# A change to a kernel

A Trainium2 kernel in Tile for eight cores. Each change is traced through the code before it is run; then its result is given, and at the end why.

## The inputs

From the reference program:

~~~python
kernel_name = 'mk_flamingo_gated_d1_seqx_r4_7b8cae'
~~~

The reference program's inputs, by name, type and shape, before any split over the cores:

~~~text
x: bfloat16 [4, 512, 512]
ctx_1024: bfloat16 [4, 512, 256]
g_xattn: bfloat16 [1]
g_ffn: bfloat16 [1]
L0_xattn_Wq: bfloat16 [128, 256]
L0_xattn_bq: bfloat16 [128]
L0_xattn_Wk: bfloat16 [128, 256]
L0_xattn_bk: bfloat16 [128]
L0_ffn_weight: bfloat16 [512, 512]
L0_ffn_gamma: bfloat16 [512]
L0_ffn_beta: bfloat16 [512]
L0_ffn_ln_weight: bfloat16 [512]
L0_ffn_ln_bias: bfloat16 [512]
~~~

## The kernel

This version passes the check below.

~~~python
import concourse.bass as bass
import concourse.tile as tile
from concourse import mybir
from concourse.libnrt import PhysicalAddress
from concourse.masks import make_identity
from concourse.replica_groups import logical_to_physical_core_id
from concourse.kernels.custom_comms.operand import get_peer_info
F32 = mybir.dt.float32
BF = mybir.dt.bfloat16
ACT = mybir.ActivationFunctionType
ALU = mybir.AluOpType
AX = mybir.AxisListType
P = 128
def input_shard_spec():
    return {
        "x": (("core_a", "core_b"), "hbm", None),
        "ctx_1024": (("core_a", "core_b"), None, None),
    }
def kernel(tc, ins, outs):
    nc = tc.nc
    x = ins["x"]
    ctx = ins["ctx_1024"]
    W = ins["L0_ffn_weight"]
    out = outs[0]
    from contextlib import ExitStack
    with ExitStack() as es:
        sb = es.enter_context(tc.sbuf_pool(name="sb", bufs=1))
        ps = es.enter_context(tc.psum_pool(name="ps", bufs=8))
        def pst(dt=F32, shape=None):
            return ps.tile(shape or [P, 512], dt, name="pt", tag="pt")
        ctx_sb = sb.tile([P, 4, 256], BF, name="ctx_sb")
        wq_sb = sb.tile([P, 256], BF, name="wq_sb")
        wk_sb = sb.tile([P, 256], BF, name="wk_sb")
        x_sb = sb.tile([P, 2, 512], BF, name="x_sb")
        w_sb = sb.tile([P, 4, 512], BF, name="w_sb")
        bq_sb = sb.tile([P, 1], BF, name="bq_sb")
        bk_sb = sb.tile([P, 1], BF, name="bk_sb")
        gam = sb.tile([P, 4], BF, name="gam")
        bet = sb.tile([P, 4], BF, name="bet")
        lnw_bc = sb.tile([P, 512], BF, name="lnw_bc")
        lnb_bc = sb.tile([P, 512], BF, name="lnb_bc")
        g2 = sb.tile([P, 2], BF, name="g2")
        nc.sync.dma_start(out=ctx_sb[:], in_=ctx[0].rearrange("(p j) c -> p j c", j=4))
        nc.scalar.dma_start(out=wq_sb[:], in_=ins["L0_xattn_Wq"][:, :])
        nc.scalar.dma_start(out=wk_sb[:], in_=ins["L0_xattn_Wk"][:, :])
        nc.sync.dma_start(out=x_sb[:], in_=x[0].rearrange("(p j) c -> p j c", j=2))
        nc.scalar.dma_start(out=bq_sb[:], in_=ins["L0_xattn_bq"][:].rearrange("(p o) -> p o", o=1))
        nc.scalar.dma_start(out=bk_sb[:], in_=ins["L0_xattn_bk"][:].rearrange("(p o) -> p o", o=1))
        nc.gpsimd.dma_start(out=g2[:, 0:1], in_=ins["g_xattn"][:].partition_broadcast(P))
        nc.gpsimd.dma_start(out=g2[:, 1:2], in_=ins["g_ffn"][:].partition_broadcast(P))
        nc.sync.dma_start(out=w_sb[:], in_=W.rearrange("(p j) k -> p j k", j=4))
        nc.gpsimd.dma_start(out=gam[:], in_=ins["L0_ffn_gamma"][:].rearrange("(p j) -> p j", j=4))
        nc.gpsimd.dma_start(out=bet[:], in_=ins["L0_ffn_beta"][:].rearrange("(p j) -> p j", j=4))
        nc.sync.dma_start(out=lnw_bc[:], in_=ins["L0_ffn_ln_weight"][:].partition_broadcast(P))
        nc.sync.dma_start(out=lnb_bc[:], in_=ins["L0_ffn_ln_bias"][:].partition_broadcast(P))
        ident = sb.tile([P, P], BF, name="ident")
        make_identity(nc, ident[:])
        ones_row = sb.tile([1, P], BF, name="ones_row")
        nc.gpsimd.memset(ones_row[:], 1.0)
        mhalf = sb.tile([P, 2], F32, name="mhalf")
        nc.gpsimd.memset(mhalf[:], -0.5)
        tg = sb.tile([P, 2], F32, name="tg")
        nc.scalar.activation(out=tg[:], in_=g2[:], func=ACT.Tanh)
        wT = sb.tile([P, 4, P], BF, name="wT")
        pw = pst(BF, [P, 4, P])
        for i, w in enumerate((wq_sb, wk_sb)):
            for c in range(2):
                nc.tensor.transpose(pw[:, 2 * i + c, :], w[:, c * P : (c + 1) * P], ident[:])
        nc.vector.tensor_copy(wT[:], pw[:])
        ctxT = sb.tile([P, 2, 4, P], BF, name="ctxT")
        for c in range(2):
            pc = pst(BF, [P, 4, P])
            for j in range(4):
                nc.tensor.transpose(pc[:, j, :], ctx_sb[:, j, c * P : (c + 1) * P], ident[:])
            nc.vector.tensor_copy(ctxT[:, c], pc[:])
        qT = sb.tile([P, 512], BF, name="qT")
        kT = sb.tile([P, 512], BF, name="kT")
        for i, (dst, b) in enumerate(((qT, bq_sb), (kT, bk_sb))):
            pq = pst()
            for c in range(2):
                nc.tensor.matmul(pq[:], lhsT=wT[:, 2 * i + c, :], rhs=ctxT[:, c], start=c == 0, stop=c == 1)
            nc.vector.tensor_scalar(out=dst[:], in0=pq[:], scalar1=b[:, 0:1], scalar2=None, op0=ALU.add)
        p_sb = sb.tile([P, 4, 512], BF, name="p_sb")
        nmax = sb.tile([P, 4], F32, name="nmax")
        ssum = sb.tile([P, 4], F32, name="ssum")
        rsum = sb.tile([P, 4], F32, name="rsum")
        diag = sb.tile([P, 4, P], BF, name="diag")
        for i in range(4):
            pe = pst()
            nc.tensor.matmul(pe[:], lhsT=qT[:, i * P : (i + 1) * P], rhs=kT[:], start=True, stop=True)
            nc.vector.tensor_reduce(out=nmax[:, i : i + 1], in_=pe[:], axis=AX.X, op=ALU.max, negate=True)
            nc.scalar.activation(
                out=p_sb[:, i, :], in_=pe[:], func=ACT.Exp, bias=nmax[:, i : i + 1], accum_out=ssum[:, i : i + 1]
            )
            nc.vector.reciprocal(rsum[:, i : i + 1], ssum[:, i : i + 1])
            nc.vector.tensor_scalar(
                out=diag[:, i, :], in0=ident[:], scalar1=rsum[:, i : i + 1], scalar2=None, op0=ALU.mult
            )
        xc = sb.tile([P, 2, 512], BF, name="xc")
        xs = sb.tile([P, 2, 512], BF, name="xs")
        xsT = sb.tile([P, 4, 2, P], BF, name="xsT")
        st = sb.tile([P, 2, 6], F32, name="st")
        mv = sb.tile([P, 2, 2], F32, name="mv")
        rs = sb.tile([P, 2], F32, name="rs")
        for i in range(2):
            nc.vector.bn_stats(st[:, i], x_sb[:, i])
            nc.vector.bn_aggr(mv[:, i], st[:, i])
        ve = sb.tile([P, 2], F32, name="ve")
        nc.vector.tensor_scalar(out=ve[:], in0=mv[:, :, 1], scalar1=1e-5, scalar2=None, op0=ALU.add)
        nc.gpsimd.tensor_tensor(out=rs[:], in0=ve[:], in1=mhalf[:], op=ALU.pow)
        nc.vector.tensor_scalar(out=rs[:], in0=rs[:], scalar1=tg[:, 0:1], scalar2=None, op0=ALU.mult)
        for i in range(2):
            nc.vector.tensor_scalar(
                out=xc[:, i], in0=x_sb[:, i], scalar1=mv[:, i, 0:1], scalar2=None, op0=ALU.subtract
            )
            nc.vector.tensor_scalar(
                out=xs[:, i],
                in0=x_sb[:, i],
                scalar1=mv[:, i, 0:1],
                scalar2=rs[:, i : i + 1],
                op0=ALU.subtract,
                op1=ALU.mult,
            )
        pxt = pst(BF, [P, 4, 2, P])
        for c in range(4):
            for i in range(2):
                nc.tensor.transpose(pxt[:, c, i, :], xs[:, i].rearrange("l (p j) -> l j p", j=4)[:, c, :], ident[:])
        nc.vector.tensor_copy(xsT[:], pxt[:])
        wmax = sb.tile([P, 1], F32, name="wmax")
        nc.vector.tensor_reduce(
            out=wmax[:], in_=w_sb[:].rearrange("p j k -> p (j k)"), axis=AX.X, op=ALU.max, apply_absolute_value=True
        )
        wmaxb = sb.tile([P, 1], BF, name="wmaxb")
        nc.vector.tensor_copy(wmaxb[:], wmax[:])
        pm = pst(BF, [1, P])
        nc.tensor.transpose(pm[:], wmaxb[:], ident[:])
        wm1 = sb.tile([1, 1], BF, name="wm1")
        nc.vector.tensor_reduce(out=wm1[:], in_=pm[:], axis=AX.X, op=ALU.max)
        pm2 = pst(F32, [P, 1])
        nc.tensor.matmul(pm2[:], lhsT=ones_row[:], rhs=wm1[:], start=True, stop=True)
        sc = sb.tile([P, 1], F32, name="sc")
        nc.vector.tensor_scalar(out=sc[:], in0=pm2[:], scalar1=tg[:, 1:2], scalar2=None, op0=ALU.mult)
        gs = sb.tile([P, 4], F32, name="gs")
        nc.vector.tensor_scalar(out=gs[:], in0=gam[:], scalar1=sc[:, 0:1], scalar2=None, op0=ALU.mult)
        sg = sb.tile([P, 4, 512], BF, name="sg")
        nc.scalar.activation(out=sg[:], in_=w_sb[:], func=ACT.Sign)
        sl = sb.tile([P, 4, 512], BF, name="sl")
        scr = sb.tile([P, 4, 512], BF, name="scr")
        cs = sb.tile([P, 4], F32, name="cs")
        bl = sb.tile([P, 4], F32, name="bl")
        gdiag = sb.tile([P, 4, P], BF, name="gdiag")
        slc = sb.tile([P, 4, 512], BF, name="slc")
        for j in range(4):
            nc.vector.scalar_tensor_tensor(
                out=sl[:, j], in0=sg[:, j], scalar=1.0, in1=lnw_bc[:], op0=ALU.mult, op1=ALU.mult,
                accum_out=cs[:, j : j + 1],
            )
            nc.vector.scalar_tensor_tensor(
                out=scr[:, j], in0=sg[:, j], scalar=1.0, in1=lnb_bc[:], op0=ALU.mult, op1=ALU.mult,
                accum_out=bl[:, j : j + 1],
            )
        nc.vector.tensor_scalar(out=cs[:], in0=cs[:], scalar1=1.0 / 512, scalar2=None, op0=ALU.mult)
        for j in range(4):
            nc.vector.tensor_scalar(
                out=slc[:, j], in0=sl[:, j], scalar1=cs[:, j : j + 1], scalar2=None, op0=ALU.subtract
            )
            nc.gpsimd.tensor_scalar(
                out=gdiag[:, j], in0=ident[:], scalar1=gs[:, j : j + 1],
                scalar2=float((1 + 1e-5) ** -0.5), op0=ALU.mult, op1=ALU.mult,
            )
        wfT = sb.tile([P, 4, 512], BF, name="wfT")
        for c in range(4):
            pf = pst()
            pv = pf[:].rearrange("k (p j) -> k j p", j=4)
            for j in range(4):
                nc.tensor.matmul(
                    pv[:, j, :], lhsT=slc[:, j, c * P : (c + 1) * P], rhs=gdiag[:, j], start=True, stop=True
                )
            nc.scalar.copy(wfT[:, c], pf[:])
        bcol = sb.tile([P, 4], F32, name="bcol")
        bt2 = sb.tile([P, 4], F32, name="bt2")
        bhl = sb.tile([P, 4, 2], BF, name="bhl")
        nc.vector.tensor_tensor(out=bcol[:], in0=bl[:], in1=gs[:], op=ALU.mult)
        nc.vector.tensor_scalar(out=bt2[:], in0=bet[:], scalar1=tg[:, 1:2], scalar2=None, op0=ALU.mult)
        nc.vector.tensor_tensor(out=bcol[:], in0=bcol[:], in1=bt2[:], op=ALU.add)
        nc.vector.tensor_copy(bhl[:, :, 0], bcol[:])
        nc.vector.tensor_tensor(out=bhl[:, :, 1], in0=bcol[:], in1=bhl[:, :, 0], op=ALU.subtract)
        pb = pst(F32, [2, 512])
        for j in range(4):
            nc.tensor.matmul(
                pb[:].rearrange("k (p j) -> k j p", j=4)[:, j, :], lhsT=bhl[:, j], rhs=ident[:], start=True, stop=True
            )
        brow = sb.tile([2, 512], BF, name="brow")
        nc.vector.tensor_copy(brow[:], pb[:])
        ones2 = sb.tile([2, P], BF, name="ones2")
        nc.gpsimd.memset(ones2[:], 1.0)
        pbb = pst()
        nc.tensor.matmul(pbb[:], lhsT=ones2[:], rhs=brow[:], start=True, stop=True)
        bias_bc = sb.tile([P, 512], F32, name="bias_bc")
        nc.scalar.copy(bias_bc[:], pbb[:])
        attT = sb.tile([P, 4, 512], BF, name="attT")
        for c in range(4):
            pa = pst()
            pv = pa[:].rearrange("n (p i) -> n i p", i=4)
            for i in range(4):
                nc.tensor.matmul(
                    pv[:, i, :], lhsT=p_sb[:, i, c * P : (c + 1) * P], rhs=diag[:, i], start=True, stop=True
                )
            if c % 2:
                nc.vector.tensor_copy(attT[:, c], pa[:])
            else:
                nc.scalar.copy(attT[:, c], pa[:])
        x1T = sb.tile([P, 4, 2, P], BF, name="x1T")
        for h in range(2):
            pt = pst(F32, [P, 2, 2, P])
            for cc in range(2):
                c = 2 * h + cc
                for k in range(4):
                    nc.tensor.matmul(
                        pt[:, cc], lhsT=attT[:, k, c * P : (c + 1) * P], rhs=xsT[:, k], start=k == 0, stop=False
                    )
                for i in range(2):
                    nc.tensor.matmul(
                        pt[:, cc, i], lhsT=xc[:, i, c * P : (c + 1) * P], rhs=ident[:], start=False, stop=i == 1
                    )
            if h:
                nc.vector.tensor_copy(x1T[:, 2 * h : 2 * h + 2], pt[:])
            else:
                nc.scalar.copy(x1T[:, 2 * h : 2 * h + 2], pt[:])
        x1b = sb.tile([P, 2, 512], F32, name="x1b")
        st2 = sb.tile([P, 2, 6], F32, name="st2")
        mv2 = sb.tile([P, 2, 2], F32, name="mv2")
        r2 = sb.tile([P, 2], F32, name="r2")
        mine = sb.tile([P, 2, 512], BF, name="mine")
        for i in range(2):
            p1 = pst()
            for k in range(4):
                nc.tensor.matmul(p1[:], lhsT=xsT[:, k, i], rhs=attT[:, k], start=k == 0, stop=False)
            nc.tensor.matmul(p1[:], lhsT=ident[:], rhs=x_sb[:, i], start=False, stop=True)
            nc.vector.bn_stats(st2[:, i], p1[:])
            nc.vector.bn_aggr(mv2[:, i], st2[:, i])
            nc.vector.tensor_scalar(
                out=r2[:, i : i + 1], in0=mv2[:, i, 1:2], scalar1=1e-10 / (1 + 1e-5), scalar2=None, op0=ALU.add
            )
            nc.gpsimd.tensor_tensor(out=r2[:, i : i + 1], in0=r2[:, i : i + 1], in1=mhalf[:, 0:1], op=ALU.pow)
            nc.vector.tensor_tensor(out=x1b[:, i], in0=p1[:], in1=bias_bc[:], op=ALU.add)
        gath = sb.tile([P, 8, 2, 512], BF, name="gath")
        with tc.collective(replica_groups=[list(range(8))], shared_outs=[gath[:]], sems=1) as cc:
            for i in range(2):
                pff = pst()
                for c in range(4):
                    nc.tensor.matmul(pff[:], lhsT=x1T[:, c, i], rhs=wfT[:, c], start=c == 0, stop=c == 3)
                nc.vector.scalar_tensor_tensor(
                    out=mine[:, i], in0=pff[:], scalar=r2[:, i : i + 1], in1=x1b[:, i], op0=ALU.mult, op1=ALU.add
                )
            for arm in tc.SwitchCoreId([mybir.EngineType.Pool, mybir.EngineType.SP], n=128):
                r = arm.logical % 8
                base = arm.logical - r
                pas = [PhysicalAddress.from_phys(logical_to_physical_core_id(base + q)) for q in range(8)]
                if r != 0:
                    info = get_peer_info(arm.pa, pas[0])
                    cc.remote_dma(
                        gath[:, r],
                        mine[:],
                        remote_sem=cc.sems[0],
                        pid=info.peer_pid,
                        routing_id=info.peer_routing_id,
                        dma_engine_mask=info.peer_dma_mask,
                    )
                else:
                    tot = sum(bin(get_peer_info(pas[q], pas[0]).peer_dma_mask).count("1") for q in range(1, 8))
                    cc.wait_entry_barrier(synchronizes=[gath[:]])
                    cc.wait_inc(cc.sems[0], tot, acquire=[gath[:]])
                    ov = out.rearrange("b (h p i) m -> (b h) p i m", h=2, i=2)
                    nc.sync.dma_start(out=ov[0], in_=mine[:])
                    for q in range(1, 8):
                        nc.sync.dma_start(out=ov[q], in_=gath[:, q])
~~~

## The check

Each version is built for the chip and then run in the instruction-level simulator with its race detector on. The run must end, and the outputs must be finite and agree with the reference within bounds. A version can fail by a data race, a semaphore race, a deadlock, NaN or inf, wrong values, a read of memory that it has not written, or a refusal by the build. The simulator fills memory that was never written with NaN and refuses most reads of bytes that still belong to an earlier tile. Tile gives a tile its slot at its first write; tiles of one tag take their slots in the order in which the code first writes them, while other ready work may be reordered; a deadlock over slots is found when the kernel is built.

## Change 1, to the kernel above

~~~diff
--- before.py
+++ after.py
@@ -1,91 +1,151 @@
+from contextlib import ExitStack
 import concourse.bass as bass
-import concourse.tile as tile
 from concourse import mybir
+from concourse.kernels.custom_comms.operand import get_peer_info
 from concourse.libnrt import PhysicalAddress
-from concourse.masks import make_identity
 from concourse.replica_groups import logical_to_physical_core_id
-from concourse.kernels.custom_comms.operand import get_peer_info
 F32 = mybir.dt.float32
 BF = mybir.dt.bfloat16
 ACT = mybir.ActivationFunctionType
 ALU = mybir.AluOpType
 AX = mybir.AxisListType
+ET = mybir.EngineType
 P = 128
+EPS = 1e-5
+SLAB = 520
 def input_shard_spec():
     return {
         "x": (("core_a", "core_b"), "hbm", None),
         "ctx_1024": (("core_a", "core_b"), None, None),
+        "L0_ffn_weight": (("core_b", "hbm"), None),
+        "L0_ffn_gamma": (("core_b", "hbm"),),
     }
+def bits(m):
+    return bin(m).count("1")
+def four(mask, k):
+    assert mask == 0xFFFF
+    return 0xF << (4 * k)
+class Arm:
+    def __init__(self, arm):
+        self.r = arm.logical % 8
+        self.h = self.r % 2
+        base = arm.logical - self.r
+        self.pas = [PhysicalAddress.from_phys(logical_to_physical_core_id(base + q)) for q in range(8)]
+        self.pa = arm.pa
+    def to(self, q):
+        return get_peer_info(self.pa, self.pas[q])
+    def mask(self, src, dst):
+        return get_peer_info(self.pas[src], self.pas[dst]).peer_dma_mask
 def kernel(tc, ins, outs):
     nc = tc.nc
-    x = ins["x"]
-    ctx = ins["ctx_1024"]
-    W = ins["L0_ffn_weight"]
+    x = ins["x"][0]
+    ctx = ins["ctx_1024"][0]
     out = outs[0]
-    from contextlib import ExitStack
     with ExitStack() as es:
         sb = es.enter_context(tc.sbuf_pool(name="sb", bufs=1))
         ps = es.enter_context(tc.psum_pool(name="ps", bufs=8))
-        def pst(dt=F32, shape=None):
+        def pst(shape=None, dt=F32):
             return ps.tile(shape or [P, 512], dt, name="pt", tag="pt")
-        ctx_sb = sb.tile([P, 4, 256], BF, name="ctx_sb")
-        wq_sb = sb.tile([P, 256], BF, name="wq_sb")
-        wk_sb = sb.tile([P, 256], BF, name="wk_sb")
-        x_sb = sb.tile([P, 2, 512], BF, name="x_sb")
-        w_sb = sb.tile([P, 4, 512], BF, name="w_sb")
-        bq_sb = sb.tile([P, 1], BF, name="bq_sb")
-        bk_sb = sb.tile([P, 1], BF, name="bk_sb")
-        gam = sb.tile([P, 4], BF, name="gam")
-        bet = sb.tile([P, 4], BF, name="bet")
-        lnw_bc = sb.tile([P, 512], BF, name="lnw_bc")
-        lnb_bc = sb.tile([P, 512], BF, name="lnb_bc")
-        g2 = sb.tile([P, 2], BF, name="g2")
-        nc.sync.dma_start(out=ctx_sb[:], in_=ctx[0].rearrange("(p j) c -> p j c", j=4))
-        nc.scalar.dma_start(out=wq_sb[:], in_=ins["L0_xattn_Wq"][:, :])
-        nc.scalar.dma_start(out=wk_sb[:], in_=ins["L0_xattn_Wk"][:, :])
-        nc.sync.dma_start(out=x_sb[:], in_=x[0].rearrange("(p j) c -> p j c", j=2))
-        nc.scalar.dma_start(out=bq_sb[:], in_=ins["L0_xattn_bq"][:].rearrange("(p o) -> p o", o=1))
-        nc.scalar.dma_start(out=bk_sb[:], in_=ins["L0_xattn_bk"][:].rearrange("(p o) -> p o", o=1))
+        def t(shape, dt, name):
+            return sb.tile(shape, dt, name=name)
+        ctx_sb = t([P, 4, 256], BF, "ctx_sb")
+        wq_sb = t([P, 256], BF, "wq_sb")
+        wk_sb = t([P, 256], BF, "wk_sb")
+        x_sb = t([P, 2, 512], BF, "x_sb")
+        w_sb = t([P, 512], BF, "w_sb")
+        bq_sb = t([P, 1], BF, "bq_sb")
+        bk_sb = t([P, 1], BF, "bk_sb")
+        gam = t([P, 1], BF, "gam")
+        lnr = t([8, P], BF, "lnr")
+        ber = t([1, 512], BF, "ber")
+        g2 = t([P, 2], BF, "g2")
+        nc.scalar.preload_act_table(ACT.Exp)
+        zero = t([P, 512], BF, "zero")
+        nc.vector.memset(zero[:], 0.0)
+        ident = t([P, P], BF, "ident")
+        nc.gpsimd.memset(ident[:], 0.0)
+        nc.gpsimd.affine_select(
+            out=ident[:], in_=ident[:], compare_op=ALU.not_equal, fill=1.0, base=0,
+            pattern=[[-1, P]], channel_multiplier=1,
+        )
+        nc.gpsimd.dma_start(out=wk_sb[:], in_=ins["L0_xattn_Wk"][:, :])
+        nc.gpsimd.dma_start(out=bk_sb[:], in_=ins["L0_xattn_bk"][:].rearrange("(p o) -> p o", o=1))
+        nc.gpsimd.dma_start(out=bq_sb[:], in_=ins["L0_xattn_bq"][:].rearrange("(p o) -> p o", o=1))
         nc.gpsimd.dma_start(out=g2[:, 0:1], in_=ins["g_xattn"][:].partition_broadcast(P))
         nc.gpsimd.dma_start(out=g2[:, 1:2], in_=ins["g_ffn"][:].partition_broadcast(P))
-        nc.sync.dma_start(out=w_sb[:], in_=W.rearrange("(p j) k -> p j k", j=4))
-        nc.gpsimd.dma_start(out=gam[:], in_=ins["L0_ffn_gamma"][:].rearrange("(p j) -> p j", j=4))
-        nc.gpsimd.dma_start(out=bet[:], in_=ins["L0_ffn_beta"][:].rearrange("(p j) -> p j", j=4))
-        nc.sync.dma_start(out=lnw_bc[:], in_=ins["L0_ffn_ln_weight"][:].partition_broadcast(P))
-        nc.sync.dma_start(out=lnb_bc[:], in_=ins["L0_ffn_ln_bias"][:].partition_broadcast(P))
-        ident = sb.tile([P, P], BF, name="ident")
-        make_identity(nc, ident[:])
-        ones_row = sb.tile([1, P], BF, name="ones_row")
-        nc.gpsimd.memset(ones_row[:], 1.0)
-        mhalf = sb.tile([P, 2], F32, name="mhalf")
-        nc.gpsimd.memset(mhalf[:], -0.5)
-        tg = sb.tile([P, 2], F32, name="tg")
-        nc.scalar.activation(out=tg[:], in_=g2[:], func=ACT.Tanh)
-        wT = sb.tile([P, 4, P], BF, name="wT")
-        pw = pst(BF, [P, 4, P])
-        for i, w in enumerate((wq_sb, wk_sb)):
+        nc.gpsimd.dma_start(out=gam[:], in_=ins["L0_ffn_gamma"][:].rearrange("(p o) -> p o", o=1))
+        for a in tc.SwitchCoreId([ET.SP], n=128):
+            h = Arm(a).h
+            hs = (h, 1 - h)
+            for s in range(2):
+                nc.sync.dma_start(
+                    out=ctx_sb[:, 2 * s : 2 * s + 2],
+                    in_=ctx[hs[s] * 256 : hs[s] * 256 + 256, :].rearrange("(j p) c -> p j c", p=P),
+                )
+            nc.sync.dma_start(out=wq_sb[:], in_=ins["L0_xattn_Wq"][:, :])
+            for s in range(2):
+                nc.sync.dma_start(
+                    out=x_sb[:, :, s * 256 : s * 256 + 256],
+                    in_=x[:, hs[s] * 256 : hs[s] * 256 + 256].rearrange("(i p) c -> p i c", p=P),
+                )
+            nc.sync.dma_start(out=w_sb[:], in_=ins["L0_ffn_weight"][:, :])
+            for k, nm in enumerate(("L0_ffn_ln_weight", "L0_ffn_ln_bias")):
+                for s in range(2):
+                    nc.sync.dma_start(
+                        out=lnr[4 * k + 2 * s : 4 * k + 2 * s + 2, :],
+                        in_=ins[nm][hs[s] * 256 : hs[s] * 256 + 256].rearrange("(c p) -> c p", p=P),
+                    )
+            for s in range(2):
+                nc.sync.dma_start(
+                    out=ber[:, s * 256 : s * 256 + 256],
+                    in_=ins["L0_ffn_beta"][hs[s] * 256 : hs[s] * 256 + 256].rearrange("(o c) -> o c", o=1),
+                )
+        ones_b = t([P, P], BF, "ones_b")
+        nc.vector.memset(ones_b[:], 1.0)
+        mhalf = t([P, 1], F32, "mhalf")
+        nc.vector.memset(mhalf[:], -0.5)
+        warm = pst()
+        for _ in range(5):
+            nc.tensor.matmul(warm[:], lhsT=zero[:, :P], rhs=zero[:], start=True, stop=True)
+        slab = t([P, SLAB], BF, "slab")
+        WT = t([P, 4, SLAB], BF, "WT")
+        aown = [t([P, 4, P], BF, f"aown{i}") for i in range(2)]
+        aoth = [t([P, 4, P], BF, f"aoth{i}") for i in range(2)]
+        mine = [t([P, 512], BF, f"mine{i}") for i in range(2)]
+        gath = [[t([P, 512], BF, f"gath{i}_{q}") for q in range(8)] for i in range(2)]
+        shared = [WT[:], aoth[0][:], aoth[1][:]] + [gath[i][q][:] for i in range(2) for q in range(1, 8)]
+        cc = es.enter_context(tc.collective(replica_groups=[list(range(8))], shared_outs=shared, sems=17))
+        sW, sA, sO = cc.sems[0], cc.sems[1:3], cc.sems[3:]
+        ctxT = t([P, 2, 4, P], BF, "ctxT")
+        for s in range(2):
+            pc = pst([P, 2, 2, P], BF)
             for c in range(2):
-                nc.tensor.transpose(pw[:, 2 * i + c, :], w[:, c * P : (c + 1) * P], ident[:])
-        nc.vector.tensor_copy(wT[:], pw[:])
-        ctxT = sb.tile([P, 2, 4, P], BF, name="ctxT")
+                for j in range(2):
+                    nc.tensor.transpose(pc[:, c, j, :], ctx_sb[:, 2 * s + j, c * P : (c + 1) * P], ident[:])
+            (nc.vector.tensor_copy if s == 0 else nc.scalar.copy)(ctxT[:, :, 2 * s : 2 * s + 2], pc[:])
+        wT = t([P, 4, P], BF, "wT")
+        for i, w in enumerate((wk_sb, wq_sb)):
+            pw = pst([P, 2, P], BF)
+            for c in range(2):
+                nc.tensor.transpose(pw[:, c, :], w[:, c * P : (c + 1) * P], ident[:])
+            (nc.vector.tensor_copy if i == 0 else nc.scalar.copy)(wT[:, 2 * i : 2 * i + 2], pw[:])
+        kT = t([P, 512], BF, "kT")
+        qT = t([P, 256], BF, "qT")
+        pk = pst()
         for c in range(2):
-            pc = pst(BF, [P, 4, P])
-            for j in range(4):
-                nc.tensor.transpose(pc[:, j, :], ctx_sb[:, j, c * P : (c + 1) * P], ident[:])
-            nc.vector.tensor_copy(ctxT[:, c], pc[:])
-        qT = sb.tile([P, 512], BF, name="qT")
-        kT = sb.tile([P, 512], BF, name="kT")
-        for i, (dst, b) in enumerate(((qT, bq_sb), (kT, bk_sb))):
-            pq = pst()
-            for c in range(2):
-                nc.tensor.matmul(pq[:], lhsT=wT[:, 2 * i + c, :], rhs=ctxT[:, c], start=c == 0, stop=c == 1)
-            nc.vector.tensor_scalar(out=dst[:], in0=pq[:], scalar1=b[:, 0:1], scalar2=None, op0=ALU.add)
-        p_sb = sb.tile([P, 4, 512], BF, name="p_sb")
-        nmax = sb.tile([P, 4], F32, name="nmax")
-        ssum = sb.tile([P, 4], F32, name="ssum")
-        rsum = sb.tile([P, 4], F32, name="rsum")
-        diag = sb.tile([P, 4, P], BF, name="diag")
-        for i in range(4):
+            nc.tensor.matmul(pk[:], lhsT=wT[:, c, :], rhs=ctxT[:, c], start=c == 0, stop=c == 1)
+        pq = pst([P, 256])
+        for c in range(2):
+            nc.tensor.matmul(pq[:], lhsT=wT[:, 2 + c, :], rhs=ctxT[:, c, 0:2], start=c == 0, stop=c == 1)
+        nc.vector.tensor_scalar(out=kT[:], in0=pk[:], scalar1=bk_sb[:, 0:1], scalar2=None, op0=ALU.add)
+        nc.scalar.activation(out=qT[:], in_=pq[:], func=ACT.Identity, bias=bq_sb[:, 0:1])
+        p_sb = t([P, 2, 512], BF, "p_sb")
+        nmax = t([P, 2], F32, "nmax")
+        ssum = t([P, 2], F32, "ssum")
+        rsum = t([P, 2], F32, "rsum")
+        diag = t([P, 2, P], BF, "diag")
+        tg = t([P, 2], F32, "tg")
+        for i in range(2):
             pe = pst()
             nc.tensor.matmul(pe[:], lhsT=qT[:, i * P : (i + 1) * P], rhs=kT[:], start=True, stop=True)
             nc.vector.tensor_reduce(out=nmax[:, i : i + 1], in_=pe[:], axis=AX.X, op=ALU.max, negate=True)
@@ -96,182 +156,222 @@
             nc.vector.tensor_scalar(
                 out=diag[:, i, :], in0=ident[:], scalar1=rsum[:, i : i + 1], scalar2=None, op0=ALU.mult
             )
-        xc = sb.tile([P, 2, 512], BF, name="xc")
-        xs = sb.tile([P, 2, 512], BF, name="xs")
-        xsT = sb.tile([P, 4, 2, P], BF, name="xsT")
-        st = sb.tile([P, 2, 6], F32, name="st")
-        mv = sb.tile([P, 2, 2], F32, name="mv")
-        rs = sb.tile([P, 2], F32, name="rs")
+            pa = pst([P, 4, P])
+            for c in range(4):
+                nc.tensor.matmul(
+                    pa[:, c, :], lhsT=p_sb[:, i, c * P : (c + 1) * P], rhs=diag[:, i], start=True, stop=True
+                )
+            (nc.scalar.copy if i == 0 else nc.vector.tensor_copy)(aown[i][:], pa[:])
+        att = aown + aoth
+        nc.scalar.activation(out=tg[:], in_=g2[:], func=ACT.Tanh)
+        xc = t([P, 2, 512], BF, "xc")
+        xs = t([P, 2, 512], BF, "xs")
+        xsT = [t([P, 4, P], BF, f"xsT{i}") for i in range(2)]
+        st = t([P, 2, 6], F32, "st")
+        mv = t([P, 2, 2], F32, "mv")
+        ve = t([P, 2], F32, "ve")
+        rs = t([P, 2], F32, "rs")
         for i in range(2):
             nc.vector.bn_stats(st[:, i], x_sb[:, i])
             nc.vector.bn_aggr(mv[:, i], st[:, i])
-        ve = sb.tile([P, 2], F32, name="ve")
-        nc.vector.tensor_scalar(out=ve[:], in0=mv[:, :, 1], scalar1=1e-5, scalar2=None, op0=ALU.add)
-        nc.gpsimd.tensor_tensor(out=rs[:], in0=ve[:], in1=mhalf[:], op=ALU.pow)
-        nc.vector.tensor_scalar(out=rs[:], in0=rs[:], scalar1=tg[:, 0:1], scalar2=None, op0=ALU.mult)
-        for i in range(2):
+            nc.vector.tensor_scalar(
+                out=ve[:, i : i + 1], in0=mv[:, i, 1:2], scalar1=EPS, scalar2=None, op0=ALU.add
+            )
+            nc.gpsimd.tensor_tensor(out=rs[:, i : i + 1], in0=ve[:, i : i + 1], in1=mhalf[:], op=ALU.pow)
+            nc.vector.tensor_scalar(
+                out=rs[:, i : i + 1], in0=rs[:, i : i + 1], scalar1=tg[:, 0:1], scalar2=None, op0=ALU.mult
+            )
             nc.vector.tensor_scalar(
                 out=xc[:, i], in0=x_sb[:, i], scalar1=mv[:, i, 0:1], scalar2=None, op0=ALU.subtract
             )
             nc.vector.tensor_scalar(
-                out=xs[:, i],
-                in0=x_sb[:, i],
-                scalar1=mv[:, i, 0:1],
-                scalar2=rs[:, i : i + 1],
-                op0=ALU.subtract,
-                op1=ALU.mult,
-            )
-        pxt = pst(BF, [P, 4, 2, P])
+                out=xs[:, i], in0=x_sb[:, i], scalar1=mv[:, i, 0:1], scalar2=rs[:, i : i + 1],
+                op0=ALU.subtract, op1=ALU.mult,
+            )
+            px = pst([P, 4, P], BF)
+            for c in range(4):
+                nc.tensor.transpose(px[:, c, :], xs[:, i, c * P : (c + 1) * P], ident[:])
+            nc.vector.tensor_copy(xsT[i][:], px[:])
+        sg = t([P, 512], BF, "sg")
+        gs = t([P, 1], F32, "gs")
+        gdiag = t([P, P], BF, "gdiag")
+        nc.scalar.activation(out=sg[:], in_=w_sb[:], func=ACT.Sign)
+        nc.gpsimd.tensor_tensor(out=gs[:], in0=gam[:], in1=tg[:, 1:2], op=ALU.mult)
+        nc.gpsimd.tensor_scalar(
+            out=gdiag[:], in0=ident[:], scalar1=gs[:, 0:1], scalar2=1.0, op0=ALU.mult, op1=ALU.mult
+        )
+        wmax = t([P, 1], F32, "wmax")
+        nc.vector.tensor_reduce(out=wmax[:], in_=w_sb[:], axis=AX.X, op=ALU.max, apply_absolute_value=True)
+        nc.vector.memset(slab[:, 512:SLAB], 0.0)
+        nc.vector.tensor_copy(slab[:, 512:513], wmax[:])
+        pf = pst([P, 4, P])
         for c in range(4):
-            for i in range(2):
-                nc.tensor.transpose(pxt[:, c, i, :], xs[:, i].rearrange("l (p j) -> l j p", j=4)[:, c, :], ident[:])
-        nc.vector.tensor_copy(xsT[:], pxt[:])
-        wmax = sb.tile([P, 1], F32, name="wmax")
-        nc.vector.tensor_reduce(
-            out=wmax[:], in_=w_sb[:].rearrange("p j k -> p (j k)"), axis=AX.X, op=ALU.max, apply_absolute_value=True
-        )
-        wmaxb = sb.tile([P, 1], BF, name="wmaxb")
-        nc.vector.tensor_copy(wmaxb[:], wmax[:])
-        pm = pst(BF, [1, P])
-        nc.tensor.transpose(pm[:], wmaxb[:], ident[:])
-        wm1 = sb.tile([1, 1], BF, name="wm1")
-        nc.vector.tensor_reduce(out=wm1[:], in_=pm[:], axis=AX.X, op=ALU.max)
-        pm2 = pst(F32, [P, 1])
-        nc.tensor.matmul(pm2[:], lhsT=ones_row[:], rhs=wm1[:], start=True, stop=True)
-        sc = sb.tile([P, 1], F32, name="sc")
-        nc.vector.tensor_scalar(out=sc[:], in0=pm2[:], scalar1=tg[:, 1:2], scalar2=None, op0=ALU.mult)
-        gs = sb.tile([P, 4], F32, name="gs")
-        nc.vector.tensor_scalar(out=gs[:], in0=gam[:], scalar1=sc[:, 0:1], scalar2=None, op0=ALU.mult)
-        sg = sb.tile([P, 4, 512], BF, name="sg")
-        nc.scalar.activation(out=sg[:], in_=w_sb[:], func=ACT.Sign)
-        sl = sb.tile([P, 4, 512], BF, name="sl")
-        scr = sb.tile([P, 4, 512], BF, name="scr")
-        cs = sb.tile([P, 4], F32, name="cs")
-        bl = sb.tile([P, 4], F32, name="bl")
-        gdiag = sb.tile([P, 4, P], BF, name="gdiag")
-        slc = sb.tile([P, 4, 512], BF, name="slc")
-        for j in range(4):
-            nc.vector.scalar_tensor_tensor(
-                out=sl[:, j], in0=sg[:, j], scalar=1.0, in1=lnw_bc[:], op0=ALU.mult, op1=ALU.mult,
-                accum_out=cs[:, j : j + 1],
-            )
-            nc.vector.scalar_tensor_tensor(
-                out=scr[:, j], in0=sg[:, j], scalar=1.0, in1=lnb_bc[:], op0=ALU.mult, op1=ALU.mult,
-                accum_out=bl[:, j : j + 1],
-            )
-        nc.vector.tensor_scalar(out=cs[:], in0=cs[:], scalar1=1.0 / 512, scalar2=None, op0=ALU.mult)
-        for j in range(4):
-            nc.vector.tensor_scalar(
-                out=slc[:, j], in0=sl[:, j], scalar1=cs[:, j : j + 1], scalar2=None, op0=ALU.subtract
-            )
-            nc.gpsimd.tensor_scalar(
-                out=gdiag[:, j], in0=ident[:], scalar1=gs[:, j : j + 1],
-                scalar2=float((1 + 1e-5) ** -0.5), op0=ALU.mult, op1=ALU.mult,
-            )
-        wfT = sb.tile([P, 4, 512], BF, name="wfT")
-        for c in range(4):
-            pf = pst()
-            pv = pf[:].rearrange("k (p j) -> k j p", j=4)
-            for j in range(4):
-                nc.tensor.matmul(
-                    pv[:, j, :], lhsT=slc[:, j, c * P : (c + 1) * P], rhs=gdiag[:, j], start=True, stop=True
-                )
-            nc.scalar.copy(wfT[:, c], pf[:])
-        bcol = sb.tile([P, 4], F32, name="bcol")
-        bt2 = sb.tile([P, 4], F32, name="bt2")
-        bhl = sb.tile([P, 4, 2], BF, name="bhl")
-        nc.vector.tensor_tensor(out=bcol[:], in0=bl[:], in1=gs[:], op=ALU.mult)
-        nc.vector.tensor_scalar(out=bt2[:], in0=bet[:], scalar1=tg[:, 1:2], scalar2=None, op0=ALU.mult)
-        nc.vector.tensor_tensor(out=bcol[:], in0=bcol[:], in1=bt2[:], op=ALU.add)
-        nc.vector.tensor_copy(bhl[:, :, 0], bcol[:])
-        nc.vector.tensor_tensor(out=bhl[:, :, 1], in0=bcol[:], in1=bhl[:, :, 0], op=ALU.subtract)
-        pb = pst(F32, [2, 512])
-        for j in range(4):
-            nc.tensor.matmul(
-                pb[:].rearrange("k (p j) -> k j p", j=4)[:, j, :], lhsT=bhl[:, j], rhs=ident[:], start=True, stop=True
-            )
-        brow = sb.tile([2, 512], BF, name="brow")
-        nc.vector.tensor_copy(brow[:], pb[:])
-        ones2 = sb.tile([2, P], BF, name="ones2")
-        nc.gpsimd.memset(ones2[:], 1.0)
-        pbb = pst()
-        nc.tensor.matmul(pbb[:], lhsT=ones2[:], rhs=brow[:], start=True, stop=True)
-        bias_bc = sb.tile([P, 512], F32, name="bias_bc")
-        nc.scalar.copy(bias_bc[:], pbb[:])
-        attT = sb.tile([P, 4, 512], BF, name="attT")
-        for c in range(4):
-            pa = pst()
-            pv = pa[:].rearrange("n (p i) -> n i p", i=4)
-            for i in range(4):
-                nc.tensor.matmul(
-                    pv[:, i, :], lhsT=p_sb[:, i, c * P : (c + 1) * P], rhs=diag[:, i], start=True, stop=True
-                )
-            if c % 2:
-                nc.vector.tensor_copy(attT[:, c], pa[:])
-            else:
-                nc.scalar.copy(attT[:, c], pa[:])
-        x1T = sb.tile([P, 4, 2, P], BF, name="x1T")
-        for h in range(2):
-            pt = pst(F32, [P, 2, 2, P])
-            for cc in range(2):
-                c = 2 * h + cc
+            nc.tensor.matmul(pf[:, c, :], lhsT=sg[:, c * P : (c + 1) * P], rhs=gdiag[:], start=True, stop=True)
+        nc.scalar.copy(slab[:, 0:512], pf[:].rearrange("k c o -> k (c o)"))
+        for a in tc.SwitchCoreId([ET.Pool], n=128):
+            m = Arm(a)
+            die = m.r // 4 * 4
+            j = m.r % 4
+            tr = []
+            for k in range(4):
+                q = die + k
+                i = m.to(q)
+                jj = (j + 2 * (q % 2)) % 4
+                dst = lambda ap: bass.Dst(ap, rid=i.peer_routing_id, pnc=i.peer_pid, write_sem=sW.sem)
+                if q % 2 == 0:
+                    pieces = [([slab[:]], [dst(WT[:, jj])])]
+                else:
+                    pieces = [
+                        ([slab[:, 0:256]], [dst(WT[:, jj, 256:512])]),
+                        ([slab[:, 256:512]], [dst(WT[:, jj, 0:256])]),
+                        ([slab[:, 512:SLAB]], [dst(WT[:, jj, 512:SLAB])]),
+                    ]
+                tr.append(bass.RemoteDMATransfer(dma_engine_mask=four(i.peer_dma_mask, k), pieces=pieces))
+            cc.remote_dma_fused(tr)
+        cc.wait_inc(sW, 16, acquire=[WT[:]])
+        for s in range(2):
+            for a in tc.SwitchCoreId([ET.Pool], n=128):
+                m = Arm(a)
+                i = m.to(m.r ^ 1)
+                cc.remote_dma(
+                    aoth[s][:], aown[s][:], remote_sem=sA[s], pid=i.peer_pid, routing_id=i.peer_routing_id,
+                    dma_engine_mask=i.peer_dma_mask,
+                )
+            cc.wait_inc(sA[s], 16, acquire=[aoth[s][:]])
+        pl = pst([P, 8], BF)
+        nc.tensor.transpose(pl[:], lnr[:], ident[0:8, 0:8])
+        lnc = t([P, 8], F32, "lnc")
+        nc.vector.tensor_copy(lnc[:], pl[:])
+        x1T = [t([P, 4, P], BF, f"x1T{i}") for i in range(2)]
+        x1b = [t([P, 512], F32, f"x1b{i}") for i in range(2)]
+        st2 = t([P, 2, 6], F32, "st2")
+        mv2 = t([P, 2, 2], F32, "mv2")
+        r2 = t([P, 2], F32, "r2")
+        dm = t([P, 2], F32, "dm")
+        mdiag = t([P, 2, P], BF, "mdiag")
+        bias_bc = t([P, 512], BF, "bias_bc")
+        csum_bc = t([P, 512], BF, "csum_bc")
+        is2 = t([P, 1], F32, "is2")
+        p1 = [None, None]
+        def x1_stage(i):
+            for g in range(2):
+                pt = pst([P, 2, P])
+                for cc_ in range(2):
+                    c = 2 * g + cc_
+                    for k in range(4):
+                        nc.tensor.matmul(pt[:, cc_], lhsT=att[c][:, k], rhs=xsT[i][:, k], start=k == 0, stop=False)
+                    nc.tensor.matmul(
+                        pt[:, cc_], lhsT=xc[:, i, c * P : (c + 1) * P], rhs=ident[:], start=False, stop=True
+                    )
+                nc.vector.tensor_scalar(
+                    out=x1T[i][:, 2 * g], in0=pt[:, 0], scalar1=lnc[:, 2 * g : 2 * g + 1], scalar2=None, op0=ALU.mult
+                )
+                nc.scalar.activation(
+                    out=x1T[i][:, 2 * g + 1], in_=pt[:, 1], func=ACT.Copy, scale=lnc[:, 2 * g + 1 : 2 * g + 2]
+                )
+            pp = pst()
+            p1[i] = pp
+            nc.tensor.matmul(pp[:], lhsT=ident[:], rhs=x_sb[:, i], start=True, stop=False)
+            for c in range(4):
                 for k in range(4):
                     nc.tensor.matmul(
-                        pt[:, cc], lhsT=attT[:, k, c * P : (c + 1) * P], rhs=xsT[:, k], start=k == 0, stop=False
+                        pp[:, c * P : (c + 1) * P], lhsT=xsT[i][:, k], rhs=att[c][:, k], start=False,
+                        stop=c == 3 and k == 3,
                     )
-                for i in range(2):
-                    nc.tensor.matmul(
-                        pt[:, cc, i], lhsT=xc[:, i, c * P : (c + 1) * P], rhs=ident[:], start=False, stop=i == 1
+            nc.vector.bn_stats(st2[:, i], pp[:])
+            nc.vector.bn_aggr(mv2[:, i], st2[:, i])
+            nc.vector.tensor_scalar(
+                out=r2[:, i : i + 1], in0=mv2[:, i, 1:2], scalar1=EPS * EPS / (1 + EPS), scalar2=is2[:, 0:1],
+                op0=ALU.add, op1=ALU.mult,
+            )
+            nc.gpsimd.tensor_tensor(out=r2[:, i : i + 1], in0=r2[:, i : i + 1], in1=mhalf[:], op=ALU.pow)
+            nc.vector.tensor_tensor(out=dm[:, i : i + 1], in0=mv[:, i, 0:1], in1=mv2[:, i, 0:1], op=ALU.subtract)
+            nc.vector.tensor_scalar(
+                out=mdiag[:, i], in0=ident[:], scalar1=dm[:, i : i + 1], scalar2=None, op0=ALU.mult
+            )
+        def const_stage():
+            wm = t([P, 1], BF, "wm")
+            nc.vector.tensor_reduce(out=wm[:], in_=WT[:, :, 512], axis=AX.X, op=ALU.max)
+            pm = pst([1, P], BF)
+            nc.tensor.transpose(pm[:], wm[:], ident[:])
+            wm1 = t([1, 1], BF, "wm1")
+            nc.vector.tensor_reduce(out=wm1[:], in_=pm[:], axis=AX.X, op=ALU.max)
+            pm2 = pst([P, 1])
+            nc.tensor.matmul(pm2[:], lhsT=ones_b[0:1, :], rhs=wm1[:], start=True, stop=True)
+            sc = t([P, 1], F32, "sc")
+            sc2 = t([P, 1], F32, "sc2")
+            nc.vector.tensor_copy(sc[:], pm2[:])
+            nc.vector.tensor_scalar(
+                out=sc2[:], in0=sc[:], scalar1=sc[:, 0:1], scalar2=1.0 / (1 + EPS), op0=ALU.mult, op1=ALU.mult
+            )
+            nc.vector.reciprocal(is2[:], sc2[:])
+            rep = t([P, 8, P], BF, "rep")
+            lns = t([P, 4], F32, "lns")
+            nc.vector.tensor_scalar(out=lns[:], in0=lnc[:, 4:8], scalar1=sc[:, 0:1], scalar2=None, op0=ALU.mult)
+            for c in range(4):
+                nc.gpsimd.tensor_scalar(
+                    out=rep[:, c], in0=ones_b[:], scalar1=lnc[:, c : c + 1], scalar2=1.0, op0=ALU.mult, op1=ALU.mult
+                )
+                nc.gpsimd.tensor_scalar(
+                    out=rep[:, 4 + c], in0=ones_b[:], scalar1=lns[:, c : c + 1], scalar2=1.0,
+                    op0=ALU.mult, op1=ALU.mult,
+                )
+            bet = t([1, 512], BF, "bet")
+            nc.gpsimd.tensor_scalar(
+                out=bet[:], in0=ber[:], scalar1=tg[0:1, 1:2], scalar2=1.0, op0=ALU.mult, op1=ALU.mult
+            )
+            pcs = pst([P, 4, P])
+            for c in range(4):
+                nc.tensor.matmul(pcs[:], lhsT=rep[:, c], rhs=wchunk(c), start=c == 0, stop=c == 3)
+            nc.scalar.copy(csum_bc[:], pcs[:].rearrange("l j o -> l (j o)"))
+            pb = pst([P, 4, P])
+            for c in range(4):
+                nc.tensor.matmul(pb[:], lhsT=rep[:, 4 + c], rhs=wchunk(c), start=c == 0, stop=False)
+            nc.tensor.matmul(
+                pb[:].rearrange("l j o -> l (j o)"), lhsT=ones_b[0:1, :], rhs=bet[:], start=False, stop=True
+            )
+            nc.scalar.copy(bias_bc[:], pb[:].rearrange("l j o -> l (j o)"))
+        def wchunk(c):
+            return WT[:, :, c * P : (c + 1) * P]
+        def ffn_stage(i):
+            pp = p1[i]
+            nc.tensor.matmul(pp[:], lhsT=ident[:], rhs=bias_bc[:], start=False, stop=True, skip_group_check=True)
+            nc.scalar.copy(x1b[i][:], pp[:])
+            pff = pst([P, 4, P])
+            for c in range(4):
+                nc.tensor.matmul(pff[:], lhsT=x1T[i][:, c], rhs=wchunk(c), start=c == 0, stop=False)
+            pf2 = pff[:].rearrange("l j o -> l (j o)")
+            nc.tensor.matmul(pf2, lhsT=mdiag[:, i], rhs=csum_bc[:], start=False, stop=True)
+            nc.vector.scalar_tensor_tensor(
+                out=mine[i][:], in0=pf2, scalar=r2[:, i : i + 1], in1=x1b[i][:], op0=ALU.mult, op1=ALU.add
+            )
+        def send_stage(i):
+            for a in tc.SwitchCoreId([ET.Pool, ET.SP], n=128):
+                m = Arm(a)
+                if m.r:
+                    n = m.to(0)
+                    dst = lambda ap: bass.Dst(
+                        ap, rid=n.peer_routing_id, pnc=n.peer_pid, write_sem=sO[7 * i + m.r - 1].sem
                     )
-            if h:
-                nc.vector.tensor_copy(x1T[:, 2 * h : 2 * h + 2], pt[:])
-            else:
-                nc.scalar.copy(x1T[:, 2 * h : 2 * h + 2], pt[:])
-        x1b = sb.tile([P, 2, 512], F32, name="x1b")
-        st2 = sb.tile([P, 2, 6], F32, name="st2")
-        mv2 = sb.tile([P, 2, 2], F32, name="mv2")
-        r2 = sb.tile([P, 2], F32, name="r2")
-        mine = sb.tile([P, 2, 512], BF, name="mine")
-        for i in range(2):
-            p1 = pst()
-            for k in range(4):
-                nc.tensor.matmul(p1[:], lhsT=xsT[:, k, i], rhs=attT[:, k], start=k == 0, stop=False)
-            nc.tensor.matmul(p1[:], lhsT=ident[:], rhs=x_sb[:, i], start=False, stop=True)
-            nc.vector.bn_stats(st2[:, i], p1[:])
-            nc.vector.bn_aggr(mv2[:, i], st2[:, i])
-            nc.vector.tensor_scalar(
-                out=r2[:, i : i + 1], in0=mv2[:, i, 1:2], scalar1=1e-10 / (1 + 1e-5), scalar2=None, op0=ALU.add
-            )
-            nc.gpsimd.tensor_tensor(out=r2[:, i : i + 1], in0=r2[:, i : i + 1], in1=mhalf[:, 0:1], op=ALU.pow)
-            nc.vector.tensor_tensor(out=x1b[:, i], in0=p1[:], in1=bias_bc[:], op=ALU.add)
-        gath = sb.tile([P, 8, 2, 512], BF, name="gath")
-        with tc.collective(replica_groups=[list(range(8))], shared_outs=[gath[:]], sems=1) as cc:
-            for i in range(2):
-                pff = pst()
-                for c in range(4):
-                    nc.tensor.matmul(pff[:], lhsT=x1T[:, c, i], rhs=wfT[:, c], start=c == 0, stop=c == 3)
-                nc.vector.scalar_tensor_tensor(
-                    out=mine[:, i], in0=pff[:], scalar=r2[:, i : i + 1], in1=x1b[:, i], op0=ALU.mult, op1=ALU.add
-                )
-            for arm in tc.SwitchCoreId([mybir.EngineType.Pool, mybir.EngineType.SP], n=128):
-                r = arm.logical % 8
-                base = arm.logical - r
-                pas = [PhysicalAddress.from_phys(logical_to_physical_core_id(base + q)) for q in range(8)]
-                if r != 0:
-                    info = get_peer_info(arm.pa, pas[0])
-                    cc.remote_dma(
-                        gath[:, r],
-                        mine[:],
-                        remote_sem=cc.sems[0],
-                        pid=info.peer_pid,
-                        routing_id=info.peer_routing_id,
-                        dma_engine_mask=info.peer_dma_mask,
-                    )
+                    g = gath[i][m.r]
+                    if m.h == 0:
+                        pieces = [([mine[i][:]], [dst(g[:])])]
+                    else:
+                        pieces = [
+                            ([mine[i][:, 0:256]], [dst(g[:, 256:512])]),
+                            ([mine[i][:, 256:512]], [dst(g[:, 0:256])]),
+                        ]
+                    cc.remote_dma_fused([bass.RemoteDMATransfer(dma_engine_mask=n.peer_dma_mask, pieces=pieces)])
                 else:
-                    tot = sum(bin(get_peer_info(pas[q], pas[0]).peer_dma_mask).count("1") for q in range(1, 8))
-                    cc.wait_entry_barrier(synchronizes=[gath[:]])
-                    cc.wait_inc(cc.sems[0], tot, acquire=[gath[:]])
-                    ov = out.rearrange("b (h p i) m -> (b h) p i m", h=2, i=2)
-                    nc.sync.dma_start(out=ov[0], in_=mine[:])
+                    ov = out.rearrange("b (h i p) m -> (b h) i p m", h=2, i=2)
+                    nc.sync.dma_start(out=ov[0, i], in_=mine[i][:])
                     for q in range(1, 8):
-                        nc.sync.dma_start(out=ov[q], in_=gath[:, q])
+                        cc.wait_inc(sO[7 * i + q - 1], bits(m.mask(q, 0)), acquire=[gath[i][q][:]])
+                        nc.sync.dma_start(out=ov[q, i], in_=gath[i][q][:])
+        x1_stage(0)
+        const_stage()
+        ffn_stage(0)
+        x1_stage(1)
+        send_stage(0)
+        ffn_stage(1)
+        send_stage(1)
~~~

### Trace

1. Hunks, in order.
 - Imports, `EPS`, `SLAB = 520`, helpers `bits`, `four` and `Arm`. The shard spec adds `L0_ffn_weight` and `L0_ffn_gamma`.
 - `pst` swaps its argument order; tag `pt` keeps 8 banks.
 - Loads: `w_sb` shrinks to [P, 512], `lnr` [8, P] and `ber` [1, 512] are new, and the SP loads move into `SwitchCoreId([ET.SP])`.
 - `ident` is built by hand; `ones_b`, `mhalf` [P, 1] and `warm` are added.
 - The collective opens early with 17 semaphores over `WT`, `aoth` and `gath`.
 - Attention is halved per core, giving `aown[i]`.
 - LayerNorm of x runs per i, giving `xsT[i]`. `slab` is built and sent on `sW`; `aown` is sent on `sA`.
 - New functions `x1_stage`, `const_stage`, `ffn_stage` and `send_stage`, with new tiles `lnc`, `st2`, `mv2`, `r2`, `dm`, `mdiag`, `bias_bc`, `csum_bc` and `is2`.
 - Call order at the end: x1(0), const, ffn(0), x1(1), send(0), ffn(1), send(1).

2. Are the loaded tiles fully written? `ctx_sb[:, 2 * s : 2 * s + 2]` covers j 0..3 for s = 0, 1. `x_sb` gets columns 0:256 and 256:512. `lnr` rows are 0:2 and 2:4 for k = 0, then 4:6 and 6:8 for k = 1, eight in all. `ber` gets both halves. `g2` gets columns 0 and 1. With h = 1, source rows 256:512 go first and 0:256 second, both in range. The loads are complete.

3. Is the identity right? The memset writes 0; `affine_select` with `not_equal` keeps 0 where p - col is nonzero and fills 1.0 on the diagonal. Both run on Pool and touch the same partitions per core, and Tile tracks the dependency. `zero` is written in full by the memset before the warm matmuls.

4. PSUM slots. In order of first write: warm 0, pc 1 and 2, pw 3 and 4, pk 5, pq 6, pe0 7, then pa0 on the bank of warm, and so on. The long-lived tile is `pp` from `x1_stage(0)`, last read by `nc.scalar.copy(x1b[i][:], pp[:])` in `ffn_stage(0)`. Between them come pm, pm2, pcs and pb, four tiles, and pff follows the copy. Five of eight banks is enough. In x1(1), pt, pt and pp1 come after pp0 has its last reader. No slot cycle appears. The largest shape, [P, 4, P] F32, is 2048 bytes, exactly one bank.

5. Accumulation groups. In `pt`, the cc_ = 0 group finishes all five matmuls before cc_ = 1 issues `start`. The PSUM page of the Trainium skill says `first_mm` clears bits and not data, so `pt[:, 0]` survives. In `pp`, the full-width `ident` × `x_sb` matmul starts the bank and the four column pieces have `start=False`, so they add. The later bias matmul with `start=False` finds the bits of its own bank still set, since `pp` holds it. The value is x1 plus bias, as intended. Reading `pp` by `bn_stats` before the bias add is ordered by Tile on the same tile.

6. Attention shapes. `pa[:, c, :]` takes `p_sb[:, i, c*P:(c+1)*P]` (128 rows by 128 columns) and `diag[:, i]`, giving attention column block c on partitions and row chunk i on the free axis. `att = aown + aoth` indexes c = 0..3 as row chunks in own-first order; `att[c][:, k]` with `xsT[i][:, k]` contracts over column block k. On core parity 1, own-first order means the same permuted columns as `x_sb`. Does the peer's `aown` have its column blocks in the peer's order? The peer has parity 1 - h, so its blocks k = 0, 1 are this core's k = 2, 3. The send is `cc.remote_dma(aoth[s][:], aown[s][:], ...)` with no swap of k. But `ctx_sb` orders rows of ctx, and key order comes from `ctxT`, also own-first; the received `aoth[s][:, k]` would therefore pair the peer's key block k with this core's `xsT` block k. Peer block 0 is global rows of half 1 - h, while `xsT[i][:, 0]` on this core is global block of half h. That looks like a permutation mismatch for the second half of the rows.

7. Is that mismatch closed by anything? `att[2]` is `aoth[0]`, read as `att[c][:, k]` with the same k for every c. `send` code for `slab` and `mine` swaps halves when parities differ, while the `aoth` send has none. No printed line swaps k. On the printed lines this is a wrong-value fault, subject to nothing unseen but the inside of `remote_dma`.

8. `slab` and `WT`. `slab[:, 512:SLAB]` is memset, then column 512 is copied over; columns 0:512 come from `pf`. On `sW`, core r sends to die + k with `four(mask, k)`, 4 engines; each receiver gets 4 senders × 4 = 16, matching `wait_inc(sW, 16)`. How three pieces on one transfer increment is inside `remote_dma_fused`, not printed. jj = (j + 2·(q%2)) % 4 is a permutation of 0..3 for each receiver, so every slice of `WT` is filled.

9. Semaphores `sA` and `sO`. `sO` has 14 entries (3..16) and 7·i + r - 1 runs 0..13, each with one sender, so no wait is shared. `sA[s]` has only the peer as sender. These close on the indices.

10. New names in `x1_stage(0)`: who writes each first? `lnc` is written by `nc.vector.tensor_copy(lnc[:], pl[:])` above the call. `mv` is written in the LayerNorm loop, `att` by copies and the peer's `cc.remote_dma`, `mhalf` by memset. `is2`?
 - Read: `scalar1=EPS * EPS / (1 + EPS), scalar2=is2[:, 0:1]` in `x1_stage`.
 - Write: `nc.vector.reciprocal(is2[:], sc2[:])`, only inside `const_stage`.
 - Calls: `x1_stage(0)` comes first, `const_stage()` second.
 Defining the function earlier or later does not matter; instructions are traced when the call runs. In traced order the read for i = 0 precedes the only write.

11. Could scheduling put the reciprocal ahead of it? Dependencies are taken from traced order, so the reciprocal is a write after that read and is held behind it. Tile gives a tile its slot at its first write, and at this read `is2` has had none. So the read reaches memory without a value of `is2` on every core and every schedule. If it got through, the bytes would be NaN, `r2[:, 0:1]` would be NaN, and `mine[0]` with it. For i = 1 the read follows `const_stage` and is sound.

12. Remaining places. `csum_bc` and `bias_bc` are written in `const_stage` before `ffn_stage(0)`. `wchunk` is defined after `const_stage` but before any call. `bet` and `rep` are written before their matmuls. In `nc.scalar.activation(... func=ACT.Identity, bias=bq_sb[:, 0:1])` the bias is bf16; the Trainium skill does not say that ScalarE refuses it. No GpSimd instruction has a PSUM operand.

13. Weighing. The unwritten read of `is2` is certain on every schedule and is met in the first x1 stage, before any output exists. The key-order mismatch of step 7 would show only at the final comparison. A refusal over the bf16 bias is possible but rests on no line. The forecast is a failure on a read of memory never written, the `is2` scalar in `x1_stage(0)`.

Verdict before the run: it reads memory that it has not written, or goes out of bounds (chance of passing: 3 in 100).

### Result

The version read memory that it had not written, or went out of bounds.

~~~text
concourse.bass_interp.WorkerFailure: Worker process crashed during simulation: 1 (exit code 1), 2 (exit code 1), 3 (exit code 1), 4 (exit code 1), 5 (exit code 1), 7 (exit code 1), 8 (exit code 1)
Worker 1 raised RuntimeError: Attempt to read data for sbuf tensor is2_2217 (id: 77) accessed memory that's uninitialized
(The other workers' errors are in this exception's `raised`, and on stderr.)
~~~

## Trying a fix

Step 10 found this fault: `is2_2217` is the `is2` operand of `x1_stage(0)`, called before `const_stage()`; worker 1 names it. The call order must supply the value first. Step 7's mismatch is also mended: `aoth` key blocks need index (k + 2) % 4.

~~~diff
--- before.py
+++ after.py
@@ -260,5 +260,6 @@
                     c = 2 * g + cc_
                     for k in range(4):
-                        nc.tensor.matmul(pt[:, cc_], lhsT=att[c][:, k], rhs=xsT[i][:, k], start=k == 0, stop=False)
+                        kb = (k + 2 * (c // 2)) % 4
+                        nc.tensor.matmul(pt[:, cc_], lhsT=att[c][:, kb], rhs=xsT[i][:, k], start=k == 0, stop=False)
                     nc.tensor.matmul(
                         pt[:, cc_], lhsT=xc[:, i, c * P : (c + 1) * P], rhs=ident[:], start=False, stop=True
@@ -276,5 +277,5 @@
                 for k in range(4):
                     nc.tensor.matmul(
-                        pp[:, c * P : (c + 1) * P], lhsT=xsT[i][:, k], rhs=att[c][:, k], start=False,
+                        pp[:, c * P : (c + 1) * P], lhsT=xsT[i][:, k], rhs=att[c][:, (k + 2 * (c // 2)) % 4], start=False,
                         stop=c == 3 and k == 3,
                     )
@@ -369,6 +370,6 @@
                         cc.wait_inc(sO[7 * i + q - 1], bits(m.mask(q, 0)), acquire=[gath[i][q][:]])
                         nc.sync.dma_start(out=ov[q, i], in_=gath[i][q][:])
+        const_stage()
         x1_stage(0)
-        const_stage()
         ffn_stage(0)
         x1_stage(1)
~~~

The reciprocal now writes `is2` before either x1 stage reads it, and `const_stage` needs nothing from those stages. Its four PSUM tiles have their last readers inside `const_stage`, and four of eight banks is enough. Own row chunks keep block k, while received chunks use the opposite pair, so both contractions match. The main remaining risk is the fused sends: their semaphore counts and piece handling were hidden by the early crash. Chance of passing: 77 in 100.

The patched version passed the check.

The run confirms that the patched order and indexing satisfy the simulator (not run on a chip). The swap cures the `is2` read but adds more order than needed: the PSUM tiles of `const_stage` now come before those of `x1_stage(0)`, so matmuls that need nothing of `WT` now wait behind ones that do. Moving only the two `r2` instructions for i = 0 after `const_stage()` would do for `is2`. The `aoth` index was not tested alone.

## Why change 1 failed

The deciding rule comes from the code and the settled behaviour of Tile: order is derived from traced accesses, so a write traced later cannot feed an earlier read. The old kernel had no `is2`; its `r2` used `scalar2=None`, with the scale folded into `gs`.

For the mended `aoth` index the rule is that both operands of a contraction must hold the same keys in one block. The old kernel computed every attention row on its own core, in one key order.

A chip would be harmed too (not run). By the code, the multiply would take whatever bytes lie at that address, so `r2` for i = 0, and `mine[0]` with it, would depend on leftover data.

The trace in hindsight. The forecast was right. Steps 10 and 11 decided it. Step 1 is false where it calls `st2`, `mv2`, `r2` and `bias_bc` new tiles: the old kernel already had all four, with the same shapes, and only the dtype of `bias_bc` changes. It is also false where it says that `mhalf` is added: the old kernel had it as [P, 2]. Step 7 is false in "swaps halves when parities differ" for `slab`: that send tests `q % 2 == 0`, the receiver's parity alone, so an odd sender swaps for an odd receiver as well. Its conclusion about `aoth` stands on the code, and the patched version mends it; the failing run stopped too early to show it, and no run isolates it. Step 8 left the increments of three-piece transfers open. The patched version keeps those lines and the wait of 16 and passed, which settles them for the simulator only, as it does the bf16 bias doubt of step 12.

To carry over. When a rewrite splits straight-line code into stage functions called in a chosen order, list for each shared tile its writing stage and its first reading call, and check them in call order rather than definition order.
